# A change to a kernel

A Trainium2 kernel in raw Bass. Each change is traced through the code before it is run; then its result is given, and at the end why.

## The inputs

From the reference program:

~~~python
kernel_name = 'mk_perceiver_d1_seqx_r2_2ac3cc'
~~~

The reference program's inputs, by name, type and shape:

~~~text
x: float32 [8, 64, 512]
ctx_1024: float32 [8, 512, 512]
L0_xattn_Wq: float32 [512, 512]
L0_xattn_bq: float32 [512]
L0_xattn_Wk: float32 [512, 512]
L0_xattn_bk: float32 [512]
L0_xattn_Wv: float32 [512, 512]
L0_xattn_bv: float32 [512]
L0_xattn_Wo: float32 [512, 512]
L0_xattn_bo: float32 [512]
L0_attn_w_qkv: float32 [512, 1536]
L0_attn_proj_matrix: float32 [16, 32, 128]
L0_attn_w_out: float32 [512, 512]
L0_attn_b_out: float32 [512]
L0_ffn_gate_w: float32 [16, 512]
L0_ffn_Wg: float32 [16, 1024, 512]
L0_ffn_Wu: float32 [16, 1024, 512]
L0_ffn_Wd: float32 [16, 512, 1024]
L0_ffn_Ws_g: float32 [1024, 512]
L0_ffn_Ws_u: float32 [1024, 512]
L0_ffn_Ws_d: float32 [512, 1024]
~~~

## The kernel

This version passes the check below. Parts that the changes do not touch are left out, as marked.

~~~python
from contextlib import ExitStack
import numpy as np
import concourse.bass as bass
from concourse import mybir
F32 = mybir.dt.float32
F32R = mybir.dt.float32r
U32 = mybir.dt.uint32
ALU = mybir.AluOpType
ACT = mybir.ActivationFunctionType
AX = mybir.AxisListType
P = 128
B, L, S, D = 8, 64, 512, 512
H, HD, FEAT = 16, 32, 128
E, CAP, FF = 16, 8, 1024
TOK = B * L
NT = TOK // P
KT = D // P
NS = S // P
NF = FF // P
HPT = P // HD
PAIRS = H // 2
SLOTS = B * CAP
KVW = 48
LGW = 32
EPS = 1e-5
BANK = 512
def perceiver_block(nc, x_d, ctx_d, wq_d, bq_d, wk_d, bk_d, wv_d, bv_d, wo_d, bo_d, wqkv_d, proj_d,
                    wout_d, bout_d, gate_d, wg_d, wu_d, wd_d, wsg_d, wsu_d, wsd_d, out_d):
    main = ExitStack()
    with main:
        def sb(stack, name, shape, dt=F32):
            return stack.enter_context(nc.sbuf_tensor(name, shape, dt))
        def sem(name):
            return main.enter_context(nc.semaphore(name))
        x = sb(main, "x", [P, NT, D])
        xn_hi = sb(main, "xn_hi", [P, KT, TOK], F32R)
        ident = sb(main, "ident", [P, P])
# ... lines 38 to 48 left out
        w_qkv = sb(early, "w_qkv", [P, KT, 3 * D])
        cross = ExitStack()
        w_o = sb(cross, "w_o", [P, KT, D])
# ... lines 52 to 63 left out
        first = ExitStack()
        wq_lo = sb(first, "wq_lo", [P, KT, D], F32R)
        first.close()
        probs_T = sb(cross, "probs_T", [P, 2, 2, NS, P])
        o_T = sb(cross, "o_T", [P, KT, TOK])
# ... lines 69 to 75 left out
        xn_lo_cross = sb(cross, "xn_lo_cross", [P, KT, TOK], F32R)
        wq_hi = sb(cross, "wq_hi", [P, KT, D], F32R)
        cross.close()
        xn_cross, wk_raw = probs[:, 0:KT], probs[:, KT:2 * KT]
# ... lines 80 to 83 left out
        first = ExitStack()
        xn_lo = sb(first, "xn_lo", [P, KT, TOK], F32R)
# ... lines 86 to 88 left out
        v_bd = sb(linear, "v_bd", [P, NT, H, 2, KVW])
        rows = ExitStack()
        att = sb(rows, "att", [P, NT, D])
        att_T = sb(rows, "att_T", [P, KT, TOK])
# ... lines 93 to 96 left out
        first = ExitStack()
        xn_lin = sb(first, "xn_lin", [P, NT, D])
        first.close()
        proj_lo = sb(linear, "proj_lo", [P, PAIRS, 2, FEAT], F32R)
        w_out = sb(linear, "w_out", [P, KT, D])
        first = ExitStack()
        proj_twice = sb(first, "proj_twice", [P, PAIRS, FEAT])
        first.close()
        relus = sb(linear, "relus", [P, 3, BANK])
        exps = sb(linear, "exps", [P, 3, BANK])
# ... lines 107 to 128 stand in the diff
        eo_slot = sb(first, "eo_slot", [P, B, D])
        first.close()
        first = ExitStack()
# ... lines 132 to 138 left out
        first = ExitStack()
# ... lines 140 to 159 left out
        first = ExitStack()
# ... lines 161 to 163 left out
        first = ExitStack()
        hid_lo = sb(first, "hid_lo", [P, 2, BANK], F32R)
        first.close()
        first = ExitStack()
# ... lines 168 to 178 left out
        first = ExitStack()
        hid_hi = sb(first, "hid_hi", [P, 2, BANK], F32R)
        first.close()
        first = ExitStack()
# ... lines 183 to 194 left out
        first = ExitStack()
        xr_lo = sb(first, "xr_lo", [P, NT, D], F32R)
        first.close()
        xn_moe = sb(route, "xn_moe", [P, NT, D])
# ... lines 199 to 213 left out
        ps = main.enter_context(nc.psum_tensor("ps", [P, 8, BANK], F32))
        def bank(n):
            return ps[:, n, :]
# ... lines 217 to 219 left out
        ctx_in, wqkv_in, wo_in, wout_in, rows_in = (sem(f"{n}_in") for n in ("ctx", "wqkv", "wo", "wout", "rows"))
# ... lines 221 to 227 left out
        stats_done, std_done, xn_done = sem("stats_done"), sem("std_done"), sem("xn_done")
        xnT_ps = sem("xnT_ps")
        w_hi, w_split, wv_split, wq_split = sem("w_hi"), sem("w_split"), sem("wv_split"), sem("wq_split")
        ctx_hi_done, ctx_split = sem("ctx_hi_done"), sem("ctx_split")
        k_ps, k_done, v_ps, v_done = sem("k_ps"), sem("k_done"), sem("v_ps"), sem("v_done")
        q_ps, q_done, bias_scaled = sem("q_ps"), sem("q_done"), sem("bias_scaled")
        score_ps, max_done, exp_done, inv_done, prob_done = (
            sem("score_ps"), sem("max_done"), sem("exp_done"), sem("inv_done"), sem("prob_done"))
        pT_ps = sem("pT_ps")
# ... lines 237 to 243 stand in the diff
        vbd_zero = sem("vbd_zero")
        feat_ps, fexp_done, frelu_done, feat_done = (
            sem("feat_ps"), sem("fexp_done"), sem("frelu_done"), sem("feat_done"))
# ... lines 247 to 262 left out
        y_ps, y_done, out_sent = sem("y_ps"), sem("y_done"), sem("out_sent")
        PROJ, TRANS, AV = (0, 1), ((2, 3), (5, 6)), 4
        SCORE = (5, 6, 7, 2, 5, 6, 7, 3)
# ... lines 266 to 272 stand in the diff
        ATT_BANK = (0, 1, 2, 7)
        LIN_ORDER = [("p", 8, 0), ("k", 0, 0), ("k", 0, 1), ("p", 9, 0), ("k", 0, 2), ("k", 0, 3), ("p", 10, 0), ("p", 11, 0)]
        for ahead, behind in ((("k", 1), ("kv", 0)), (("k", 2), ("kv", 1)), (("k", 3), ("kv", 2)),
                              (("q", 0), ("kv", 3))):
            for r in range(4):
                LIN_ORDER += [(*ahead, r), (*behind, r)]
# ... lines 279 to 284 left out
        QKV_BY = [("dve",)] * 4 + [("act", "dve")] * 4 + [("dve",)] * 4
        SHARED = [("s", i) for i in range(NF)]
        ITEMS, REST = SHARED[:1], SHARED[1:]
# ... lines 288 to 311 left out
        STRIPES = (B - 1, *range(B - 1))
# ... lines 313 to 315 left out
            row = SLOTS * (e % 2) + CAP * b
            queue.dma_start(eo_slot[CAP * e:CAP * (e + 1), b, :], eo_of(e)[row:row + CAP, :]).then_inc(eo_sent[e % 2], 16)
# ... lines 318 to 326 stand in the diff
            for dt in range(KT):
                sp.dma_start(wk_raw[:, dt], wk_d[:, dt]).then_inc(wk_in[dt], 16)
                sp.dma_start(ctx_raw[:, dt], ctx_d[0, :, dt]).then_inc(ctx0_in[dt], 16)
            for tile, src in ((bias_k, bk_d), (bias_q, bq_d), (bias_v, bv_d)):
                sp.dma_start(tile[:], src).then_inc(bias_in, 16)
            sp.dma_start(wv_raw[:], wv_d).then_inc(wv_in, 16)
            sp.dma_start(x[:], x_d.rearrange("(t p) d -> p t d", p=P)).then_inc(x_in, 16)
            sp.dma_start(wq_raw[:], wq_d).then_inc(wq_in, 16)
            sp.dma_start(bo_rows[:], bo_d.partition_broadcast(P)).then_inc(rows_in, 16)
            with sp.Fori(1, B) as b:
                sp.wait_ge(ctx_split, b + KT - 1)
                sp.dma_start(ctx_raw[:], ctx_d[b]).then_inc(ctx_in, 16)
            sp.dma_start(w_o[:], wo_d).then_inc(wo_in, 16)
            sp.dma_start(w_qkv[:], wqkv_d).then_inc(wqkv_in, 16)
            sp.wait_ge(x_done, NT)
            sp.dma_start(bout_rows[:], bout_d.partition_broadcast(P)).then_inc(rows_in, 16)
            for q in range(4):
                sp.dma_start(proj_twice[HD * q:HD * (q + 1)], proj_d[q % 2]).then_inc(proj_in, 16)
# ... lines 345 to 352 stand in the diff
            sp.dma_start(w_u0[:], wu_d[0]).then_inc(wu_in[0], 16)
            sp.dma_start(w_d0[:], wd_d[0]).then_inc(wd_in[0], 16)
            sp.dma_start(ws_d[:], wsd_d).then_inc(wsd_in, 16)
            sp.wait_ge(att_done, 2 * NT)
            sp.dma_start(w_g0[:], wg_d[0]).then_inc(wg_in[0], 16)
            def expert_load(kind, e):
                tiles, src, arrived, used = {"g": (w_g, wg_d, wg_in, g_ps), "u": (w_u, wu_d, wu_in, u_ps),
                                             "d": (w_d, wd_d, wd_in, down_ps)}[kind]
                if e >= 2:
                    n = AT["e", e - 2]
                    sp.wait_ge(used, downs_upto(n) if kind == "d" else n + 1)
                sp.dma_start(tiles[e % 2][:], src[e]).then_inc(arrived[e % 2], 16)
            expert_load("g", 1)
            expert_load("u", 1)
            sp.wait_ge(slot_ps, 2 * KT)
# ... lines 368 to 373 left out
            sp.wait_ge(g_ps, AT["s", NF - 2] + 1)
            for e in range(LATE, E - 1):
                sp.wait_ge(eo_done, e + 1)
                for b in range(B if e < E - 2 else B // 2):
                    send_row(sp, e, b)
            for t in range(NT):
                sp.wait_ge(y_done, t + 1)
                sp.dma_start(out_d[P * t:P * (t + 1), :], x[:, t, :]).then_inc(out_sent, 16)
            sp.wait_ge(out_sent, 16 * NT)
        @block.gpsimd
        def _(pool):
            pool.memset(ident[:], 0.0).then_inc(consts, 1)
# ... lines 386 to 390 left out
            for hh in range(HPT):
                pool.memset(head_mask[HD * hh:HD * (hh + 1), hh % 2:hh % 2 + 1], 1.0).then_inc(consts, 1)
            pool.wait_ge(consts, 4 + HPT)
            pool.affine_select(out=ident[:], in_=ident[:], compare_op=ALU.not_equal, fill=1.0, base=0,
                               pattern=[[-1, P]], channel_multiplier=1).then_inc(consts, 1)
            def add_row_bias(i, row_bias):
                pool.wait_ge(xn_done, NT * (i + 1))
                for t in range(NT):
# ... lines 399 to 416 stand in the diff
            pool.tensor_copy(expert_of[:], ident[0:E, 0:E].unsqueeze(2).to_broadcast([E, E, CAP])).then_inc(expert_map, 1)
            pool.wait_ge(slot_ps, 2 * KT)
            pool.memset(give_last_T[:], 0.0).then_inc(last_T_zero, 1)
        @block.scalar
        def _(act):
            def ln_std(k, tiles=range(NT)):
                for t in tiles:
                    act.wait_ge(stats_done, NT * k + t + 1)
                    act.activation(std[:, t:t + 1], var_eps[:, t:t + 1], ACT.Sqrt).then_inc(std_done, 1)
            def xn_high_tile(t):
                toks = slice(P * t, P * (t + 1))
                act.wait_ge(xnT_ps, 2 * KT + t + 1)
                act.copy(xn_hi[:, :, toks], bank(ROW_BANK + t).rearrange("p (k c) -> p k c", k=KT)).then_inc(xn_hi_done, 1)
            def rows_high(tiles):
# ... lines 431 to 440 stand in the diff
            def first_high():
                for dt in range(KT):
                    act.wait_ge(wk_in[dt], 16)
                    act.copy(wk_hi[:, dt], wk_raw[:, dt]).then_inc(w_hi, 1)
                    act.wait_ge(ctx0_in[dt], 16)
                    act.copy(ctx_hi[:, 0, dt], ctx_raw[:, dt]).then_inc(ctx_hi_done, 1)
            def v_out(b, st):
                act.wait_ge(v_ps, b * NS + st + 1)
                act.copy(v_s[:, st, :], bank(PROJ[st % 2])).then_inc(v_done, 1)
# ... lines 450 to 453 left out
            def q_out(ht):
                act.wait_ge(q_ps, ht + 1)
                act.activation(q_T[:, ht, :], bank(Q_BANK[ht]), ACT.Identity,
                               bias=bias_q_scaled[:, ht:ht + 1], scale=HD ** -0.5).then_inc(q_done, 1)
            def probs_T_out(b, tiles=range(KT)):
                for ht in tiles:
                    act.wait_ge(pT_ps, b * PAIRS + 2 * ht + 1)
                    act.copy(probs_T[:, ht % 2, 0].rearrange("p s c -> p (s c)"), bank(TRANS[ht % 2][0])).then_inc(pT_done[0], 1)
            def exponent(b, p):
                act.wait_ge(max_done, b * PAIRS + p + 1)
                act.activation(probs[:, p, :], bank(SCORE[p]), ACT.Exp, bias=neg_max[:, p:p + 1], scale=1.0,
                               accum_out=row_sum[:, p:p + 1]).then_inc(exp_done, 1)
# ... lines 466 to 473 left out
            for dt in range(KT):
                act.copy(wv_hi[:, dt], wv_raw[:, dt]).then_inc(w_hi, 1)
            act.wait_ge(bias_in, 48)
            ln_std(0, (0, 1))
            act.wait_ge(wq_in, 16)
            for dt in range(KT):
                act.copy(wq_hi[:, dt], wq_raw[:, dt]).then_inc(w_hi, 1)
            for ht in range(KT):
                k_out(0, ht, first=True)
            ln_std(0, (2, 3))
# ... lines 484 to 490 stand in the diff
            q_out(0)
            for p in range(GROUP - 1):
                exponent(0, p)
            q_out(2)
            for p in range(GROUP - 1, PAIRS):
                exponent(0, p)
            def step(b, par, more=True):
# ... lines 498 to 502 left out
                probs_T_out(b - 1, (0, 1))
                k_out(b, 3)
                probs_T_out(b - 1, (2, 3))
                values_and_exponents(b)
            with act.Fori(1, B - 1, 2) as b:
# ... lines 508 to 529 stand in the diff
            act.wait_ge(proj_in, 64)
# ... lines 531 to 541 stand in the diff
                    act.wait_ge(feat_ps, u + 1)
                    act.activation(exps[:, u % 3, :], bank(u % 3), ACT.Exp).then_inc(fexp_done, 1)
                    if act_relus(u):
                        act.activation(relus[:, u % 3, :], bank(u % 3), ACT.Relu).then_inc(frelu_done, 1)
                    u += 1
                elif kind == "kv":
                    if w % 2 == 0:
                        act.wait_ge(kv_ps, w + 1)
                        act.copy(kv[:, r, HPT * i:HPT * (i + 1), :],
                                 ps[:, 3, 0:HPT * 2 * KVW].rearrange("p (h c) -> p h c", h=HPT)).then_inc(kv_done[0], 1)
# ... lines 552 to 554 left out
            for dt in (0, 2):
                act.wait_ge(attT_ps, dt + 1)
                act.copy(att_T[:, dt, :], bank(ATT_BANK[dt])).then_inc(attT_act, 1)
            def shared_high_gu(i):
# ... lines 559 to 561 left out
                act.copy(ws_g_hi[:], ws_g[:, g_stripe(i)]).then_inc(ws_hi_done, 1)
                act.copy(ws_u_hi[:], ws_u[:, i]).then_inc(ws_hi_done, 1)
            def shared_high_d(i):
                if i:
                    act.wait_ge(down_ps, downs_upto(AT["s", i - 1]))
                act.copy(ws_d_hi[:], ws_d[:, i, :]).then_inc(ws_hi_done, 1)
# ... lines 568 to 643 left out
        def _(dve):
# ... lines 645 to 649 left out
            def ln_stats(t):
                link(dve.bn_stats(stats[:, t, :], x[:, t, :]))
                link(dve.bn_aggr(mean_var[:, t, :], stats[:, t, :]))
                dve.tensor_scalar(var_eps[:, t:t + 1], mean_var[:, t, 1:2], EPS, None, ALU.add).then_inc(stats_done, 1)
            def ln_rows(k, t, xn):
                r, v, w = rstd[:, t:t + 1], var_eps[:, t:t + 1], newton[:, t:t + 1]
                dve.wait_ge(std_done, NT * k + t + 1)
                link(dve.reciprocal(r, std[:, t:t + 1]))
                link(dve.scalar_tensor_tensor(out=w, in0=r, scalar=r, in1=v, op0=ALU.mult, op1=ALU.mult))
                link(dve.tensor_scalar(w, w, -0.5, 1.5, ALU.mult, ALU.add))
# ... lines 660 to 685 stand in the diff
                                  ALU.subtract).then_inc(ctx_split, 1)
            def w_low(n, lo, raw, hi):
                dve.wait_ge(w_hi, n)
                dve.tensor_tensor(lo, raw, hi.bitcast(F32), ALU.subtract).then_inc(w_split, 1)
            def first_low():
                for dt in range(KT):
                    w_low(dt + 1, wk_lo[:, dt], wk_raw[:, dt], wk_hi[:, dt])
                    dve.wait_ge(ctx_hi_done, dt + 1)
                    dve.tensor_tensor(ctx_lo[:, 0, dt], ctx_raw[:, dt], ctx_hi[:, 0, dt].bitcast(F32),
                                      ALU.subtract).then_inc(ctx_split, 1)
            def q_out(ht):
                dve.wait_ge(q_ps, ht + 1)
                dve.tensor_scalar(q_T[:, ht, :], bank(Q_BANK[ht]), bias_q[:, ht:ht + 1], HD ** -0.5,
                                  ALU.add, ALU.mult).then_inc(q_done, 1)
            def probs_T_out(b, tiles=range(KT)):
                for ht in tiles:
                    dve.wait_ge(pT_ps, b * PAIRS + 2 * ht + 2)
                    dve.tensor_copy(probs_T[:, ht % 2, 1].rearrange("p s c -> p (s c)"), bank(TRANS[ht % 2][1])).then_inc(pT_done[1], 1)
            def o_out(b):
                dve.wait_ge(o_ps, b * KT + KT)
                dve.tensor_tensor(o_T[:, :, bass.ds(b * L, L)],
                                  bank(AV)[:, 0:KT * L].rearrange("p (t l) -> p t l", l=L),
                                  bias_v[:].unsqueeze(2).to_broadcast([P, KT, L]), ALU.add).then_inc(o_done, 1)
            def normalise(b, p):
                dve.wait_ge(exp_done, b * PAIRS + p + 1)
# ... lines 711 to 728 left out
            for dt in range(KT):
                dve.wait_ge(w_hi, KT + dt + 1)
                dve.tensor_tensor(wv_lo[:, dt], wv_raw[:, dt], wv_hi[:, dt].bitcast(F32), ALU.subtract).then_inc(wv_split, 1)
            dve.wait_ge(bias_in, 48)
            dve.tensor_scalar(bias_q_scaled[:], bias_q[:], HD ** -0.5, None, ALU.mult).then_inc(bias_scaled, 1)
            dve.wait_ge(x_in, 16)
            ln_stats(0)
            ln_stats(1)
            ln_rows(0, 0, xn_cross)
            ln_rows(0, 1, xn_cross)
            ln_stats(2)
            ln_stats(3)
            ln_rows(0, 2, xn_cross)
            ln_rows(0, 3, xn_cross)
# ... lines 743 to 749 stand in the diff
            normalise(0, 0)
            normalise(0, 1)
# ... lines 752 to 755 left out
            for p in range(GROUP, PAIRS):
                normalise(0, p)
            def step(b, par, more=True):
                if more:
                    ctx_low(b + 1, 1 - par)
                probs_T_out(b - 1)
                o_out(b - 1)
                softmax(b)
            with dve.Fori(1, B - 1, 2) as b:
# ... lines 765 to 778 stand in the diff
                    rows, to = slice(64 * pr, 64 * (pr + 1)), slice(64 * (1 - pr), 64 * (2 - pr))
                    highs[0] += 1
                    dve.wait_ge(high_done, highs[0])
# ... lines 782 to 803 stand in the diff
                    dve.wait_ge(fexp_done, u + 1)
                    dst = k_feat[i % 2][:, r, :] if kind == "k" else q_feat[:, 4 * i + r, :]
                    if kind == "k" and i >= 2:
                        dve.wait_ge(kv_ps, NT * (i - 1))
                    if act_relus(u):
                        dve.wait_ge(frelu_done, sum(act_relus(v) for v in range(u + 1)))
                        dve.scalar_tensor_tensor(out=dst, in0=exps[:, u % 3, :], scalar=1.0,
                                                 in1=relus[:, u % 3, :], op0=ALU.min,
                                                 op1=ALU.add).then_inc(feat_done, 1)
                    else:
                        link(dve.tensor_scalar(exps[:, u % 3, :], exps[:, u % 3, :], 1.0, None, ALU.min))
                        dve.scalar_tensor_tensor(out=dst, in0=bank(u % 3), scalar=0.0, in1=exps[:, u % 3, :],
                                                 op0=ALU.max, op1=ALU.add).then_inc(feat_done, 1)
# ... lines 817 to 819 left out
                elif kind == "kv":
                    if w % 2:
                        dve.wait_ge(kv_ps, w + 1)
                        dve.tensor_copy(kv[:, r, HPT * i:HPT * (i + 1), :],
                                        ps[:, 4, 0:HPT * 2 * KVW].rearrange("p (h c) -> p h c", h=HPT)).then_inc(kv_done[1], 1)
# ... lines 825 to 843 left out
            for dt in (1, 3):
                dve.wait_ge(attT_ps, dt + 1)
                dve.tensor_copy(att_T[:, dt, :], bank(ATT_BANK[dt])).then_inc(attT_dve, 1)
            def shared_low_gu(i):
                g = g_stripe(i)
                for j, (lo, raw, hi) in enumerate(((ws_g_lo[:, g], ws_g[:, g], ws_g_hi), (ws_u_lo[:, i], ws_u[:, i], ws_u_hi))):
                    dve.wait_ge(ws_hi_done, 3 * i + j + 1)
                    dve.tensor_tensor(lo, raw, hi[:].bitcast(F32), ALU.subtract).then_inc(ws_split, 1)
            def shared_low_d(i):
                dve.wait_ge(ws_hi_done, 3 * i + 3)
                dve.tensor_tensor(ws_d_lo[:, i, :], ws_d[:, i, :], ws_d_hi[:].bitcast(F32), ALU.subtract).then_inc(ws_split, 1)
            dve.wait_ge(gate_hi_done, 1)
# ... lines 856 to 862 stand in the diff
                for t in tiles:
                    dve.wait_ge(xr_hi_done, t + 1)
                    dve.tensor_tensor(xr_lo[:, t, :], xn_moe[:, t, :], xr_hi[t].bitcast(F32), ALU.subtract).then_inc(xr_split, 1)
# ... lines 866 to 873 left out
            def hidden_low(n):
                dve.wait_ge(hid_hi_done, shared_before(n) + 1)
                dve.tensor_tensor(hid_lo[:, side(n), :], hid[:, side(n), :], hid_hi[:, side(n), :].bitcast(F32),
                                  ALU.subtract).then_inc(hid_split, 1)
            def item_sum(n, tiles=range(NT)):
                kind, i = ITEMS[n][:2]
                if kind == "s":
                    if shared_before(n):
                        dve.wait_ge(sx_done, NT * shared_before(n) + tiles[0])
                    for t in tiles:
                        dve.wait_ge(down_ps, downs_upto(n) - NT + t + 1 + (n == LAST_SHARED and t >= NT // 2))
                        dve.tensor_tensor(x[:, t, :], bank(shared_down_bank(n, t)), x[:, t, :], ALU.add).then_inc(sx_done, 1)
                elif n == LAST:
                    dve.wait_ge(down_ps, downs_upto(n))
                    dve.tensor_copy(hid[64:P, side(n), :], ps[64:P, 6 + side(n), :]).then_inc(last_done[1], 1)
# ... lines 889 to 975 left out
            for t in range(NT):
                dve.wait_ge(y_ps, t + 1)
# ... lines 978 to 991 stand in the diff
                    for i, (a, c) in enumerate(((l_hi, r_hi), (l_hi, r_lo), (l_lo, r_hi))):
                        ins = pe.matmul(dst, a(dt), c(dt), start=(dt == 0 and i == 0), stop=(dt == KT - 1 and i == 2))
                return ins
            def first_keys():
                for dt in range(KT):
                    pe.wait_ge(w_split, dt + 1)
                    pe.wait_ge(ctx_split, dt + 1)
                    for ht in range(KT):
                        cols = slice(P * ht, P * (ht + 1))
# ... lines 1001 to 1005 left out
            def project_k(b, par, tiles=range(KT)):
                pe.wait_ge(ctx_split, b + KT)
                for ht in tiles:
                    if ht >= 2:
                        pe.wait_ge(k_done, b * KT + ht - 1)
                    else:
                        pe.wait_ge(v_done, b * NS + ht - 1)
                    cols = slice(P * ht, P * (ht + 1))
# ... lines 1014 to 1016 left out
            def project_v(b, par, st, first=False):
# ... lines 1018 to 1023 left out
                cols = slice(P * st, P * (st + 1))
                product3(bank(PROJ[st % 2]),
                         (lambda dt: ctx_hi[:, par, dt, cols], lambda dt: ctx_lo[:, par, dt, cols]),
                         (lambda dt: wv_hi[:, dt, :], lambda dt: wv_lo[:, dt, :])).then_inc(v_ps, 1)
# ... lines 1028 to 1035 left out
            def values_and_scores(b, par):
                for g in range(2):
                    pe.wait_ge(k_done, b * KT + 2 * g + 2)
                    if g == 0:
                        pe.wait_ge(exp_done, b * PAIRS)
                    else:
                        pe.wait_ge(exp_done, b * PAIRS + GROUP - 1)
# ... lines 1043 to 1045 left out
            def probs_transpose(b, ht):
                if ht == 0:
                    pe.wait_ge(exp_done, b * PAIRS + PAIRS)
# ... lines 1049 to 1062 stand in the diff
                        cols = slice(P * ht + HD * j, P * ht + HD * (j + 1))
                        ins = pe.matmul(ps[HD * j:HD * (j + 1), AV, L * ht:L * (ht + 1)], v_s[:, st, cols],
                                        probs_T[:, ht % 2, pr, st, L * side:L * (side + 1)],
                                        start=(st == 0), stop=(st == NS - 1), skip_group_check=True)
                ins.then_inc(o_ps, 1)
            def attention(b):
                pe.wait_ge(v_done, b * NS + NS)
                attend(b, 0)
                attend(b, 1)
                probs_transpose(b, 2)
                probs_transpose(b, 3)
                attend(b, 2)
                attend(b, 3)
            pe.wait_ge(consts, HPT + 5)
            first_keys()
# ... lines 1078 to 1084 stand in the diff
                for dt in range(KT):
                    if ht == 0:
                        pe.wait_ge(wq_split, dt + 1)
                        pe.wait_ge(xn_split, dt + 1)
                    for i, (w, c) in enumerate(((wq_hi, xn_hi), (wq_hi, xn_lo_cross), (wq_lo, xn_hi))):
                        ins = pe.matmul(bank(Q_BANK[ht]), w[:, dt, cols], c[:, dt, :],
                                        start=(dt == 0 and i == 0), stop=(dt == KT - 1 and i == 2))
                ins.then_inc(q_ps, 1)
            pe.wait_ge(xn_split, 2)
# ... lines 1094 to 1098 left out
            pe.wait_ge(v_done, NS)
# ... lines 1100 to 1102 left out
            pe.wait_ge(exp_done, GROUP - 1)
            score_group(0, 1)
            def step(b, par):
                project_k(b, par, range(KT - 1))
                probs_transpose(b - 1, 0)
                probs_transpose(b - 1, 1)
                project_k(b, par, (KT - 1,))
                attention(b - 1)
# ... lines 1111 to 1160 stand in the diff
                    qkv_project(i)
# ... lines 1162 to 1169 stand in the diff
                        for pr in range(2):
                            for part in range(2):
                                ins = pe.matmul(ps[:, u % 3, 2 * FEAT * pr:2 * FEAT * (pr + 1)],
                                                kl_halves[:, i, pr, P * r:P * (r + 1)],
                                                proj_parts[part][:, 2 * i + pr].rearrange("p h f -> p (h f)"),
                                                start=(part == 0), stop=(part == 1))
                    else:
                        for part in range(2):
                            ins = pe.matmul(bank(u % 3), proj_parts[part][:, 2 * i + r // 2, r % 2, :],
                                            ql_halves[:, i, r // 2, :], start=(part == 0), stop=(part == 1))
                    ins.then_inc(feat_ps, 1)
                    u += 1
                elif kind == "kv":
# ... lines 1183 to 1190 stand in the diff
                                        v_bd[:, r, HPT * i + hh].rearrange("p u c -> p (u c)"), start=True, stop=True)
                    ins.then_inc(kv_ps, 1)
                    w += 1
# ... lines 1194 to 1206 left out
            for t in range(NT):
                pe.wait_ge(att_done, NT + t + 1)
                for dt in range(KT):
                    ins = pe.transpose(ps[:, ATT_BANK[dt], P * t:P * (t + 1)], att[:, t, P * dt:P * (dt + 1)], ident[:])
# ... lines 1211 to 1214 left out
            pe.wait_ge(wout_in, 16)
            def moe_transpose(t):
                pe.wait_ge(xn_done, 2 * NT + t + 1)
# ... lines 1218 to 1224 stand in the diff
                if 2 <= n < LAST and not is_expert(n - 2):
                    pe.wait_ge(sx_done, NT * shared_before(n - 2) + 2)
                if is_expert(n):
# ... lines 1228 to 1234 left out
                else:
                    i = ITEMS[n][1]
                    hi, lo = shared_parts
# ... lines 1238 to 1434 left out
~~~

## The check

Each version is built for the chip and then run in the instruction-level simulator with its race detector on. The run must end, and the outputs must be finite and agree with the reference within bounds. A version can fail by a data race, a semaphore race, a deadlock, NaN or inf, wrong values, a read of memory that it has not written, or a refusal by the build. The simulator fills memory that was never written with NaN and refuses most reads of bytes that still belong to an earlier tile.

## Change 1, to the kernel above

~~~diff
--- before.py
+++ after.py
@@ -107,22 +107,29 @@
         den = sb(linear, "den", [P, 8, 8])
         den_inv = sb(linear, "den_inv", [P, 8, 8])
         first = ExitStack()
-        wqkv_hi = sb(first, "wqkv_hi", [P, KT, 3 * D], F32R)
+        wlk_hi = sb(first, "wlk_hi", [P, KT, D], F32R)
+        wlk_lo = sb(first, "wlk_lo", [P, KT, D], F32R)
+        wlq_hi = sb(first, "wlq_hi", [P, KT, D], F32R)
+        wlq_lo = sb(first, "wlq_lo", [P, KT, D], F32R)
         first.close()
         q_feat = sb(linear, "q_feat", [P, H, TOK])
         first = ExitStack()
-        wqkv_lo = sb(first, "wqkv_lo", [P, KT, 3 * D], F32R)
+        sb(first, "kv_gap", [P, KT, D])
+        wlv_hi = sb(first, "wlv_hi", [P, KT, D], F32R)
+        wlv_lo = sb(first, "wlv_lo", [P, KT, D], F32R)
         first.close()
         kv = sb(linear, "kv", [P, NT, H, 2 * KVW])
         linear.close()
         early.close()
         proj_parts = (proj_hi, proj_lo)
-        def qkv_cols(part):
-            if part < 4:
-                return slice(0, KT), slice(D + P * part, D + P * (part + 1))
-            if part < 8:
-                return slice(part - 4, part - 3), slice(2 * D, 3 * D)
-            return slice(0, KT), slice(P * (part - 8), P * (part - 7))
+        def qkv_weights(i):
+            if i < 4:
+                return w_qkv[:, i, 2 * D:3 * D], wlv_hi[:, i, :], wlv_lo[:, i, :]
+            raw, hi, lo = (D, wlk_hi, wlk_lo) if i < 8 else (0, wlq_hi, wlq_lo)
+            cols = slice(P * (i % 4), P * (i % 4 + 1))
+            return w_qkv[:, :, raw + cols.start:raw + cols.stop], hi[:, :, cols], lo[:, :, cols]
+        QKV_ORDER = (4, 5, 6, 0, 1, 2, 3, 7, 8, 9, 10, 11)
+        QKV_AT = {n: i + 1 for i, n in enumerate(QKV_ORDER)}
         moe = ExitStack()
         first = ExitStack()
         sb(first, "stripe_gap", [P, D])
@@ -237,7 +244,7 @@
         pT_done = [sem("pT_done_act"), sem("pT_done_dve")]
         o_ps, o_done = sem("o_ps"), sem("o_done")
         xbias_done, res_ps, x_done = sem("xbias_done"), sem("res_ps"), sem("x_done")
-        qkv_hi_done, qkv_lo_dve, qkv_lo_pool = sem("qkv_hi_done"), sem("qkv_lo_dve"), sem("qkv_lo_pool")
+        qkv_hi_done, qkv_lo_done = sem("qkv_hi_done"), sem("qkv_lo_done")
         xn_hi_done, xn_split = sem("xn_hi_done"), sem("xn_split")
         qkv_ps, high_done, qkv_act, qkv_dve = sem("qkv_ps"), sem("high_done"), sem("qkv_act"), sem("qkv_dve")
         proj_hi_done, proj_split = sem("proj_hi_done"), sem("proj_split")
@@ -266,7 +273,7 @@
         GROUP = PAIRS // 2
         FIRST_K = 4
         Q_BANK = (3, 4, 0, 1)
-        LN_BANK, RES_BANK = (2, 4), (0, 0)
+        LN_BANK, RES_BANK = 2, ((7, 0, 1, 7), (0, 1, 2, 3))
         ROW_BANK = 4
         LOGIT_T_BANK, LOGIT_BANK, GATHER_BANK = 2, 3, (2, 3, 6, 7)
         BY_DVE = (5, 7)
@@ -318,9 +325,13 @@
         def gathered(g):
             return bank(GATHER_BANK[g % 4]).rearrange("p (t e s) -> p t e s", t=2, e=E)
         def qkv_bank(n):
-            return n % 4 if n < 8 else n - 4
+            return n if n < 8 else n - 4
         def qkv_count(n, who):
-            return sum(who in by for by in QKV_BY[:n + 1])
+            return sum(who in QKV_BY[m] for m in QKV_ORDER[:QKV_AT[n]])
+        def rows_copied(b, ht, pr):
+            if b == B - 1:
+                return pT_done[0], (B - 1) * KT + 2 * ht + pr + 1
+            return pT_done[pr], b * KT + ht + 1
         block = main.enter_context(nc.Block())
         @block.sync
         def _(sp):
@@ -345,8 +356,7 @@
             sp.dma_start(w_out[:], wout_d).then_inc(wout_in, 16)
             sp.wait_ge(xbias_done, 2 * NT)
             sp.dma_start(gate[:], gate_d).then_inc(gate_in, 16)
-            sp.wait_ge(qkv_lo_dve, KT)
-            sp.wait_ge(qkv_lo_pool, 2 * KT)
+            sp.wait_ge(qkv_lo_done, 3 * KT)
             sp.dma_start(ws_g[:], wsg_d).then_inc(wsg_in, 16)
             sp.wait_ge(kv_ps, NT * KT)
             sp.dma_start(ws_u[:], wsu_d).then_inc(wsu_in, 16)
@@ -399,18 +409,20 @@
                     pool.tensor_tensor(x[:, t, :], x[:, t, :], row_bias[:], ALU.add).then_inc(xbias_done, 1)
             pool.wait_ge(rows_in, 16)
             add_row_bias(0, bo_rows)
-            pool.wait_ge(xn_done, 2 * NT)
+            def weights_low(parts):
+                for i in parts:
+                    raw, hi, lo = qkv_weights(i)
+                    pool.wait_ge(qkv_hi_done, i + 1)
+                    pool.tensor_tensor(lo, raw, hi.bitcast(F32), ALU.subtract).then_inc(qkv_lo_done, 1)
+            weights_low(range(4))
+            pool.wait_ge(v_ps, B * NS)
             pool.memset(v_bd[:], 0.0).then_inc(vbd_zero, 1)
             pool.wait_ge(vbd_zero, 1)
             for par in range(2):
                 rows = slice(L * par, L * (par + 1))
                 pool.memset(v_bd[rows, :, :, par, HD:HD + 1], 1.0).then_inc(vbd_zero, 1)
             pool.wait_ge(vbd_zero, 3)
-            for part in range(4, 12):
-                tiles, cols = qkv_cols(part)
-                pool.wait_ge(qkv_hi_done, part + 1)
-                pool.tensor_tensor(wqkv_lo[:, tiles, cols], w_qkv[:, tiles, cols],
-                                   wqkv_hi[:, tiles, cols].bitcast(F32), ALU.subtract).then_inc(qkv_lo_pool, 1)
+            weights_low(range(4, 12))
             pool.wait_ge(rows_in, 32)
             add_row_bias(1, bout_rows)
             pool.wait_ge(res_ps, 2 * NT)
@@ -431,10 +443,13 @@
                 for t in tiles:
                     act.wait_ge(xn_done, 2 * NT + t + 1)
                     act.copy(xr_hi[t], xn_moe[:, t, :]).then_inc(xr_hi_done, 1)
-            def xn_high(k):
+            def xn_high():
                 for dt in range(KT):
-                    act.wait_ge(xnT_ps, KT * k + dt + 1)
-                    act.copy(xn_hi[:, dt, :], bank(LN_BANK[k] + dt)).then_inc(xn_hi_done, 1)
+                    act.wait_ge(xnT_ps, dt + 1)
+                    act.copy(xn_hi[:, dt, :], bank(LN_BANK + dt)).then_inc(xn_hi_done, 1)
+            def xn_high_linear(t):
+                act.wait_ge(xnT_ps, KT + t + 1)
+                act.copy(xn_hi[:, :, P * t:P * (t + 1)], bank(t).rearrange("p (k c) -> p k c", k=KT)).then_inc(xn_hi_done, 1)
             def ctx_high(b, par):
                 act.wait_ge(ctx_in, b * 16)
                 act.copy(ctx_hi[:, par], ctx_raw[:]).then_inc(ctx_hi_done, 1)
@@ -484,7 +499,7 @@
             act.wait_ge(wv_split, KT)
             for st in range(NS - 1):
                 v_out(0, st)
-            xn_high(0)
+            xn_high()
             v_out(0, NS - 1)
             ctx_high(1, 1)
             act.wait_ge(bias_scaled, 1)
@@ -508,22 +523,42 @@
                 step(b, 1)
                 step(b + 1, 0)
             step(B - 1, 1, more=False)
-            probs_T_out(B - 1)
+            def last_probs_T_out(ht):
+                for pr in range(2):
+                    act.wait_ge(pT_ps, (B - 1) * PAIRS + 2 * ht + pr + 1)
+                    act.copy(probs_T[:, ht % 2, pr].rearrange("p s c -> p (s c)"), bank(TRANS[ht % 2][pr])).then_inc(pT_done[0], 1)
             def qkv_high(parts):
-                for part in parts:
-                    tiles, cols = qkv_cols(part)
-                    act.copy(wqkv_hi[:, tiles, cols], w_qkv[:, tiles, cols]).then_inc(qkv_hi_done, 1)
+                for i in parts:
+                    raw, hi, lo = qkv_weights(i)
+                    act.copy(hi, raw).then_inc(qkv_hi_done, 1)
             def heads_high(n, halves, ht):
-                act.wait_ge(qkv_ps, n + 1)
+                act.wait_ge(qkv_ps, QKV_AT[n])
                 for pr in range(2):
                     rows = slice(64 * pr, 64 * (pr + 1))
                     act.copy(halves[rows, ht, pr, :], ps[rows, qkv_bank(n), :]).then_inc(high_done, 1)
-            ln_std(1)
-            act.wait_ge(x_done, NT)
+            def values_out(n):
+                act.wait_ge(qkv_ps, QKV_AT[n])
+                act.wait_ge(vbd_zero, 3)
+                act.copy(v_bd[0:L, n - 4, :, 0, 0:HD],
+                         ps[0:L, qkv_bank(n), :].rearrange("p (h c) -> p h c", c=HD)).then_inc(qkv_act, 1)
             act.wait_ge(wqkv_in, 16)
             qkv_high(range(4))
-            xn_high(1)
+            ln_std(1, (0,))
+            last_probs_T_out(0)
+            ln_std(1, (1,))
+            last_probs_T_out(1)
+            ln_std(1, (2,))
+            last_probs_T_out(2)
+            last_probs_T_out(3)
+            for t in range(NT - 1):
+                xn_high_linear(t)
+            act.wait_ge(o_ps, B * KT)
             qkv_high(range(4, 8))
+            ln_std(1, (3,))
+            values_out(4)
+            values_out(5)
+            xn_high_linear(NT - 1)
+            values_out(6)
             for n in range(4):
                 heads_high(n, kl_halves, n)
                 qkv_high((8 + n,))
@@ -531,11 +566,7 @@
             for i in range(2):
                 act.activation(proj_hi[:, :, i, :], proj_twice[:], ACT.Identity,
                                scale=head_mask[:, i:i + 1]).then_inc(proj_hi_done, 1)
-            for n in range(4, 8):
-                act.wait_ge(qkv_ps, n + 1)
-                act.wait_ge(vbd_zero, 3)
-                act.copy(v_bd[0:L, n - 4, :, 0, 0:HD],
-                         ps[0:L, n % 4, :].rearrange("p (h c) -> p h c", c=HD)).then_inc(qkv_act, 1)
+            values_out(7)
             u = w = 0
             for kind, i, r in LIN_ORDER:
                 if kind in "kq":
@@ -660,26 +691,28 @@
                 link(dve.tensor_tensor(r, r, w, ALU.mult))
                 dve.tensor_scalar(xn[:, t, :], x[:, t, :], mean_var[:, t, 0:1], r,
                                   ALU.subtract, ALU.mult).then_inc(xn_done, 1)
-            def residual_ln(k, xn, ahead_of_last=None):
-                for t in range(NT):
-                    if ahead_of_last and t == NT - 1:
-                        ahead_of_last()
-                    dve.wait_ge(xbias_done, NT * (k - 1) + t + 1)
-                    dve.wait_ge(res_ps, NT * (k - 1) + t + 1)
-                    dve.tensor_tensor(x[:, t, :], bank(RES_BANK[k - 1] + t), x[:, t, :], ALU.add).then_inc(x_done, 1)
-                    dve.wait_ge(x_done, NT * (k - 1) + t + 1)
-                    ln_stats(t)
-                    ln_rows(k, t, xn)
+            def residual_ln(k, t, xn):
+                dve.wait_ge(xbias_done, NT * (k - 1) + t + 1)
+                dve.wait_ge(res_ps, NT * (k - 1) + t + 1)
+                dve.tensor_tensor(x[:, t, :], bank(RES_BANK[k - 1][t]), x[:, t, :], ALU.add).then_inc(x_done, 1)
+                dve.wait_ge(x_done, NT * (k - 1) + t + 1)
+                ln_stats(t)
+                ln_rows(k, t, xn)
             def xn_low_tile(t):
                 toks = slice(P * t, P * (t + 1))
                 dve.wait_ge(xn_hi_done, 2 * KT + t + 1)
                 dve.tensor_tensor(xn_lo_moe[:, :, toks], bank(ROW_BANK + t).rearrange("p (k c) -> p k c", k=KT),
                                   xn_hi[:, :, toks].bitcast(F32), ALU.subtract).then_inc(xn_split, 1)
-            def xn_low(k, lo):
+            def xn_low():
                 for dt in range(KT):
-                    dve.wait_ge(xn_hi_done, KT * k + dt + 1)
-                    dve.tensor_tensor(lo[:, dt, :], bank(LN_BANK[k] + dt), xn_hi[:, dt, :].bitcast(F32),
+                    dve.wait_ge(xn_hi_done, dt + 1)
+                    dve.tensor_tensor(xn_lo_cross[:, dt, :], bank(LN_BANK + dt), xn_hi[:, dt, :].bitcast(F32),
                                       ALU.subtract).then_inc(xn_split, 1)
+            def xn_low_linear(t):
+                toks = slice(P * t, P * (t + 1))
+                dve.wait_ge(xn_hi_done, KT + t + 1)
+                dve.tensor_tensor(xn_lo[:, :, toks], bank(t).rearrange("p (k c) -> p k c", k=KT),
+                                  xn_hi[:, :, toks].bitcast(F32), ALU.subtract).then_inc(xn_split, 1)
             def ctx_low(b, par):
                 dve.wait_ge(ctx_hi_done, b + KT)
                 dve.tensor_tensor(ctx_lo[:, par], ctx_raw[:], ctx_hi[:, par].bitcast(F32),
@@ -743,7 +776,7 @@
             for dt in range(KT):
                 dve.wait_ge(w_hi, 2 * KT + dt + 1)
                 dve.tensor_tensor(wq_lo[:, dt], wq_raw[:, dt], wq_hi[:, dt].bitcast(F32), ALU.subtract).then_inc(wq_split, 1)
-            xn_low(0, xn_lo_cross)
+            xn_low()
             ctx_low(1, 1)
             q_out(1)
             maxima(0, 0)
@@ -765,14 +798,13 @@
                 step(b, 1)
                 step(b + 1, 0)
             step(B - 1, 1, more=False)
-            probs_T_out(B - 1)
+            for t in range(NT - 1):
+                residual_ln(1, t, xn_lin)
+            xn_low_linear(0)
             o_out(B - 1)
-            residual_ln(1, xn_lin)
-            def qkv_low(part):
-                tiles, cols = qkv_cols(part)
-                dve.wait_ge(qkv_hi_done, part + 1)
-                dve.tensor_tensor(wqkv_lo[:, tiles, cols], w_qkv[:, tiles, cols],
-                                  wqkv_hi[:, tiles, cols].bitcast(F32), ALU.subtract).then_inc(qkv_lo_dve, 1)
+            xn_low_linear(1)
+            xn_low_linear(2)
+            residual_ln(1, NT - 1, xn_lin)
             highs = [0]
             def heads_low(n, halves, ht):
                 for pr in range(2):
@@ -782,22 +814,23 @@
                     ins = dve.tensor_tensor(halves[to, ht, pr, :], ps[rows, qkv_bank(n), :],
                                             halves[rows, ht, pr, :].bitcast(F32), ALU.subtract)
                 ins.then_inc(qkv_dve, 1)
-            qkv_low(0)
-            xn_low(1, xn_lo)
+            def values_out(n):
+                dve.wait_ge(qkv_ps, QKV_AT[n])
+                dve.wait_ge(vbd_zero, 3)
+                dve.tensor_copy(v_bd[L:P, n - 4, :, 1, 0:HD],
+                                ps[L:P, qkv_bank(n), :].rearrange("p (h c) -> p h c", c=HD)).then_inc(qkv_dve, 1)
+            values_out(4)
+            values_out(5)
+            xn_low_linear(NT - 1)
+            values_out(6)
             for n in range(4):
-                if n < 3:
-                    qkv_low(n + 1)
                 heads_low(n, kl_halves, n)
+            values_out(7)
             for i in range(2):
                 dve.wait_ge(proj_hi_done, i + 1)
                 dve.scalar_tensor_tensor(out=proj_lo[:, :, i, :], in0=proj_twice[:], scalar=head_mask[:, i:i + 1],
                                          in1=proj_hi[:, :, i, :].bitcast(F32), op0=ALU.mult,
                                          op1=ALU.subtract).then_inc(proj_split, 1)
-            for n in range(4, 8):
-                dve.wait_ge(qkv_ps, n + 1)
-                dve.wait_ge(vbd_zero, 3)
-                dve.tensor_copy(v_bd[L:P, n - 4, :, 1, 0:HD],
-                                ps[L:P, n % 4, :].rearrange("p (h c) -> p h c", c=HD)).then_inc(qkv_dve, 1)
             u = w = a = 0
             for kind, i, r in LIN_ORDER:
                 if kind in "kq":
@@ -856,7 +889,10 @@
             dve.tensor_tensor(gate_lo[:], gate[:], gate_hi[:].bitcast(F32), ALU.subtract).then_inc(gate_split, 1)
             shared_low_gu(0)
             shared_low_d(0)
-            residual_ln(2, xn_moe, lambda: xn_low_tile(0))
+            for t in range(NT - 1):
+                residual_ln(2, t, xn_moe)
+            xn_low_tile(0)
+            residual_ln(2, NT - 1, xn_moe)
             for t in range(1, NT):
                 xn_low_tile(t)
             def rows_low(tiles):
@@ -978,14 +1014,20 @@
                 dve.tensor_tensor(x[:, t, :], bank(Y_BANK[t]), x[:, t, :], ALU.add).then_inc(y_done, 1)
         @block.tensor
         def _(pe):
-            def ln_transpose(k, xn):
+            def ln_transpose():
                 for t in range(NT):
-                    pe.wait_ge(xn_done, NT * k + t + 1)
+                    pe.wait_ge(xn_done, t + 1)
                     for dt in range(KT):
-                        ins = pe.transpose(ps[:, LN_BANK[k] + dt, P * t:P * (t + 1)], xn[:, t, P * dt:P * (dt + 1)],
+                        ins = pe.transpose(ps[:, LN_BANK + dt, P * t:P * (t + 1)], xn_cross[:, t, P * dt:P * (dt + 1)],
                                            ident[:])
                         if t == NT - 1:
                             ins.then_inc(xnT_ps, 1)
+            def linear_transpose(t):
+                pe.wait_ge(xn_done, NT + t + 1)
+                pe.wait_ge(x_done, min(t + 2, NT))
+                for dt in range(KT):
+                    ins = pe.transpose(ps[:, t, P * dt:P * (dt + 1)], xn_lin[:, t, P * dt:P * (dt + 1)], ident[:])
+                ins.then_inc(xnT_ps, 1)
             def product3(dst, lhs, rhs):
                 (l_hi, l_lo), (r_hi, r_lo) = lhs, rhs
                 for dt in range(KT):
@@ -1049,14 +1091,14 @@
                 for pr in range(2):
                     pe.wait_ge(prob_done, b * PAIRS + 2 * ht + pr + 1)
                     if ht >= 2:
-                        pe.wait_ge(pT_done[pr], b * KT + ht - 1)
+                        pe.wait_ge(*rows_copied(b, ht - 2, pr))
                     for st in range(NS):
                         ins = pe.transpose(ps[:, TRANS[ht % 2][pr], P * st:P * (st + 1)],
                                            probs[:, 2 * ht + pr, P * st:P * (st + 1)], ident[:])
                     ins.then_inc(pT_ps, 1)
             def attend(b, ht):
                 for pr in range(2):
-                    pe.wait_ge(pT_done[pr], b * KT + ht + 1)
+                    pe.wait_ge(*rows_copied(b, ht, pr))
                 for st in range(NS):
                     for j in range(HPT):
                         pr, side = j // 2, (j + ht) % 2
@@ -1078,7 +1120,7 @@
             for st in range(NS - 1):
                 project_v(0, 0, st, first=True)
             pe.wait_ge(k_done, 2)
-            ln_transpose(0, xn_cross)
+            ln_transpose()
             project_v(0, 0, NS - 1, first=True)
             def project_q(ht):
                 cols = slice(P * ht, P * (ht + 1))
@@ -1111,50 +1153,63 @@
                 values_and_scores(b, par)
             for b in range(1, B):
                 step(b, b % 2)
+            def residual(k, t, rows_T, w, behind=None):
+                for dt in range(KT):
+                    if behind and dt == KT // 2:
+                        behind()
+                    ins = pe.matmul(bank(RES_BANK[k][t]), rows_T[:, dt, P * t:P * (t + 1)], w[:, dt, :],
+                                    start=(dt == 0), stop=(dt == KT - 1))
+                ins.then_inc(res_ps, 1)
+            def cross_residual(t):
+                pe.wait_ge(o_done, 2 * (t + 1))
+                residual(0, t, o_T, w_o)
+            pe.wait_ge(wo_in, 16)
+            pe.wait_ge(exp_done, B * PAIRS)
+            cross_residual(0)
+            pe.wait_ge(v_done, B * NS)
+            cross_residual(1)
             probs_transpose(B - 1, 0)
             probs_transpose(B - 1, 1)
-            attention(B - 1)
-            def residual(k, rows_T, w, behind=None):
-                for t in range(NT):
-                    for dt in range(KT):
-                        if behind and t == NT - 1 and dt == KT // 2:
-                            behind(1)
-                        ins = pe.matmul(bank(RES_BANK[k] + t), rows_T[:, dt, P * t:P * (t + 1)], w[:, dt, :],
-                                        start=(dt == 0), stop=(dt == KT - 1))
-                    ins.then_inc(res_ps, 1)
-                    if behind and t == 2:
-                        behind(0)
-            pe.wait_ge(o_done, B)
-            pe.wait_ge(wo_in, 16)
-            residual(0, o_T, w_o)
-            ln_transpose(1, xn_lin)
+            cross_residual(2)
+            attend(B - 1, 0)
+            attend(B - 1, 1)
+            probs_transpose(B - 1, 2)
+            probs_transpose(B - 1, 3)
+            linear_transpose(0)
+            linear_transpose(1)
+            attend(B - 1, 2)
+            attend(B - 1, 3)
+            linear_transpose(2)
+            cross_residual(3)
             def qkv_out(n):
                 if "act" in QKV_BY[n]:
                     pe.wait_ge(qkv_act, qkv_count(n, "act"))
                 if "dve" in QKV_BY[n]:
                     pe.wait_ge(qkv_dve, qkv_count(n, "dve"))
             def qkv_project(n):
-                if 4 <= n < 8:
+                if n >= 8:
                     qkv_out(n - 4)
-                if n < 4:
-                    pe.wait_ge(qkv_lo_dve, n + 1)
-                else:
-                    pe.wait_ge(qkv_lo_pool, 4 if n < 8 else n - 3)
-                w_part = wqkv_hi, wqkv_lo
+                pe.wait_ge(qkv_lo_done, 4 if 4 <= n < 8 else KT + n + 1 if n < 4 else n + 1)
+                pe.wait_ge(xn_split, KT + n - 3 if 4 <= n < 8 else KT + NT)
+                if n == 4:
+                    pe.wait_ge(o_done, B)
+                if n == 7:
+                    pe.wait_ge(x_done, NT)
+                w_part = (wlk_hi, wlk_lo) if n < 4 else (wlv_hi, wlv_lo) if n < 8 else (wlq_hi, wlq_lo)
                 xn_part = xn_hi, xn_lo
+                cols = slice(P * (n % 4), P * (n % 4 + 1))
                 for dt in range(KT):
-                    if n == 0:
-                        pe.wait_ge(xn_split, KT + dt + 1)
                     for i, (wi, xi) in enumerate(((0, 0), (0, 1), (1, 0))):
                         if 4 <= n < 8:
-                            a = xn_part[xi][:, dt, P * (n - 4):P * (n - 3)]
-                            c = w_part[wi][:, dt, 2 * D:3 * D]
+                            a, c = xn_part[xi][:, dt, cols], w_part[wi][:, dt, :]
                         else:
-                            a, c = w_part[wi][:, dt, qkv_cols(n)[1]], xn_part[xi][:, dt, :]
+                            a, c = w_part[wi][:, dt, cols], xn_part[xi][:, dt, :]
                         ins = pe.matmul(bank(qkv_bank(n)), a, c, start=(dt == 0 and i == 0), stop=(dt == KT - 1 and i == 2))
                 ins.then_inc(qkv_ps, 1)
-            for n in range(8):
+            for n in QKV_ORDER[:8]:
                 qkv_project(n)
+                if n == 5:
+                    linear_transpose(NT - 1)
             u = w = a = 0
             for kind, i, r in LIN_ORDER:
                 if kind == "p":
@@ -1162,8 +1217,8 @@
                 elif kind in "kq":
                     if u == 0:
                         pe.wait_ge(proj_split, 2)
-                    if u < 3 or (kind, r) == ("q", 0):
-                        qkv_out(4 + u if u < 3 else 8 + i)
+                    if u == 0 or (kind, r) == ("q", 0):
+                        qkv_out(7 if u == 0 else 8 + i)
                     if u >= 3:
                         pe.wait_ge(feat_done, u - 2)
                     if kind == "k":
@@ -1183,8 +1238,8 @@
                     pe.wait_ge(feat_done, 4 * i + r + 1)
                     if w >= 2:
                         pe.wait_ge(kv_done[w % 2], w // 2)
-                    else:
-                        qkv_out(7 + w)
+                    elif w:
+                        qkv_out(8)
                     for hh in range(HPT):
                         ins = pe.matmul(ps[:, 3 + w % 2, 2 * KVW * hh:2 * KVW * (hh + 1)],
                                         k_feat[i % 2][:, r, FEAT * hh:FEAT * (hh + 1)],
@@ -1218,7 +1273,10 @@
                 for dt in range(KT):
                     ins = pe.transpose(ps[:, ROW_BANK + t, P * dt:P * (dt + 1)], xn_moe[:, t, P * dt:P * (dt + 1)], ident[:])
                 ins.then_inc(xnT_ps, 1)
-            residual(1, att_T, w_out, moe_transpose)
+            for t in range(NT - 1):
+                residual(1, t, att_T, w_out)
+            moe_transpose(0)
+            residual(1, NT - 1, att_T, w_out, lambda: moe_transpose(1))
             moe_transpose(2)
             def item_up(n, weights, shared_parts, off, in_, done):
                 dst = 2 * (side(n)) + off
~~~

### Trace

1. The hunks, in order.
- Tiles: `wqkv_hi`/`wqkv_lo` become `wlk_hi`, `wlk_lo`, `wlq_hi`, `wlq_lo` (over `q_feat`) and `kv_gap`, `wlv_hi`, `wlv_lo` (over `kv`). `qkv_weights`, `QKV_ORDER` and `QKV_AT` are new.
- Semaphores: `qkv_lo_done` replaces `qkv_lo_dve` and `qkv_lo_pool`.
- Banks: `LN_BANK` is 2, `RES_BANK` is `((7, 0, 1, 7), (0, 1, 2, 3))`, and `qkv_bank(n)` is n below 8.
- Counts: `qkv_count` follows `QKV_ORDER`; `rows_copied` is new.
- sync: one wait, `qkv_lo_done` at 12.
- gpsimd: all low weight parts move here; the `v_bd` memset waits for `v_ps`.
- scalar: it copies both `pr` halves of the last transposed probabilities, and splits the linear rows per tile.
- vector: `residual_ln` becomes per tile; tiles 0 to 2 precede `o_out(B - 1)`, tile 3 follows `xn_low_linear(2)`.
- tensor: `linear_transpose`, `cross_residual` and a new tail order; the k/q/kv waits are renumbered.

2. Sizes. KT = 4 and D = 512, so each new tile takes 4*512*4 = 8192 bytes. Four make 32768, the size of `q_feat` (16*512*4). The gap and two tiles make 24576, the size of `kv` (4*16*96*4). The region does not grow. What lies under `wlv_hi` and `wlk_hi` during the cross phase depends on tile lines left out.

3. `rows_copied`. For b = 7 it returns `pT_done[0], (B - 1) * KT + 2 * ht + pr + 1`. Scalar adds 4 to `pT_done[0]` for each b from 0 to 6, which gives 28, then `last_probs_T_out` adds one for each (ht, pr). For ht = 0 the targets are 29 and 30; for ht = 3 they are 35 and 36. The counts agree. Is a `probs_T` slot overwritten before `attend` reads it? Copy ht = 2 waits for the transpose that PE issues after `attend(B - 1, 0)`, and the Trainium skill's TensorE page says that matmuls complete in program order. That closes it.

4. Banks of the early residuals. `cross_residual(0)` writes bank 7 behind `pe.wait_ge(exp_done, B * PAIRS)`, and scores 2 and 6 used bank 7, so their reads are over. `cross_residual(1)` writes bank 0 behind `v_done` at 32, when `PROJ` has been emptied. `cross_residual(2)` writes bank 1 under the same wait. `o_done` is wanted at 2, 4 and 6, and the vector engine's `step(B - 1)` has run `o_out(B - 2)`, which gives 7. These three can proceed.

5. Vector side for tiles 0 to 2. `residual_ln(1, t, xn_lin)` waits for `xbias_done` at t + 1 and `res_ps` at t + 1; the three residuals of step 4 supply `res_ps` = 3. Each call increments `x_done` once, so after t = 2 `x_done` is 3. The standard deviations come from scalar's `ln_std(1, (0,))`, `(1,)` and `(2,)`, which stand among `last_probs_T_out(0)`, `(1)` and `(2)`. The third needs `stats_done` 7, which needs only residual 2, issued on PE before `attend(B - 1, 0)`. No cycle is found there.

6. `linear_transpose(t)` on PE, with NT = 512 / 128 = 4. Its waits are `pe.wait_ge(xn_done, NT + t + 1)` and `pe.wait_ge(x_done, min(t + 2, NT))`.
- t = 0: `x_done` at 2. Bank 0 held residual 1, which is read at that count. Reached.
- t = 1: `x_done` at 3. Bank 1 held residual 2. Reached.
- t = 2: min(4, 4) = 4, so `x_done` at 4.
- t = 3: min(5, 4) = 4.

Can `x_done` reach 4 before the t = 2 transpose is issued?

7. The fourth increment comes from `residual_ln(1, NT - 1, xn_lin)`, whose add waits for `dve.wait_ge(res_ps, NT * (k - 1) + t + 1)`, that is `res_ps` at 4. The fourth `res_ps` increment is `cross_residual(3)`. PE's order is `attend(B - 1, 3)`, `linear_transpose(2)`, `cross_residual(3)`. PE therefore stands at `x_done` >= 4 in front of the one instruction group that could lead to it.

8. Could another increment of `x_done` help? The printed code increments it only in the add of `residual_ln`, and that function's own `dve.wait_ge(x_done, NT * (k - 1) + t + 1)` counts exactly one per tile. The k = 2 calls come later on the vector queue. An increment hidden elsewhere would break this count, since tile t would then not be awaited. None is printed.

9. Does the vector queue offer another way out? Its order is tiles 0, 1, 2, `xn_low_linear(0)`, `o_out(B - 1)`, `xn_low_linear(1)`, `xn_low_linear(2)`, then tile 3. `xn_low_linear(2)` waits for `xn_hi_done` at 4 + 3 = 7. Scalar's `xn_high_linear(2)` supplies that after `xnT_ps` at 7, which `linear_transpose(2)` supplies. So vector stands in front of tile 3 waiting for the same transpose. This is a second closing of the same cycle: even if only the `res_ps` wait were met, vector would not have issued the fourth add.

10. Do all engines come this far? PE passes `attend(B - 1, 2)` and `(3)` once copies 33 to 36 of `pT_done[0]` are made. Scalar reaches them after `ln_std(1, (2,))`, which step 5 supplies. `o_ps` then reaches its last count, vector makes `o_out(B - 1)`, and scalar stands in `xn_high_linear(2)`. The stall is the same on every schedule.

11. The remaining places, briefly. `QKV_ORDER` puts 4, 5, 6 first. `qkv_project(4)` waits for `qkv_lo_done` at 4, given by parts 0 to 3, which are `wlv`; n = 0 waits for 5, n = 3 for 8, n = 8 for 9, n = 11 for 12. These match gpsimd's order. `qkv_bank(4)` is bank 4, `AV`, guarded by `o_done` at 8. `qkv_bank(7)` is bank 7, guarded by `x_done` at 4. `heads_high` uses `QKV_AT[0]` = 4, which is the position of n = 0. `linear_transpose(3)` writes bank 3 after tile 3 and would be satisfiable there. All of these lie beyond the stall, apart from gpsimd's low parts 0 to 3.

12. Weighing. The cycle of steps 6 to 9 is certain: PE at `x_done` 4, `x_done` 4 behind `res_ps` 4, `res_ps` 4 behind PE. Possible overlaps of the new weight tiles with live cross tiles cannot be judged, because the layout lines are left out, and nothing printed shows one. The forecast is that the kernel hangs, with PE at `linear_transpose(2)`.

Verdict before the run: it deadlocks (chance of passing: 3 in 100).

### Result

The version deadlocked.

~~~text
DeadlockException: Deadlock detected!
simulate(): machine quiescent with 44 timeline(s) still parked — deadlock:
  core 0 I-1595: parked on SemWait { wait: SyncWait { sync_type: semaphore, id: 170, ant_name: Some("xn_hi_done"), wait_mode: sem_ge_imm, wait_value: Some(7), wait_reg: None }, receive_overhead_ns: 7 }
  core 0 I-250: parked on SemWait { wait: SyncWait { sync_type: semaphore, id: 168, ant_name: Some("qkv_hi_done"), wait_mode: sem_ge_imm, wait_value: Some(5), wait_reg: None }, receive_overhead_ns: 35 }
  core 0 I-4335: parked on SemWait { wait: SyncWait { sync_type: semaphore, id: 167, ant_name: Some("x_done"), wait_mode: sem_ge_imm, wait_value: Some(4), wait_reg: None }, receive_overhead_ns: 29 }
[cut]
~~~

## Trying a fix

Step 6 names the fault, and steps 7 to 9 close the cycle: I-4335 waits for `x_done` 4, which is PE at `linear_transpose(2)`, and I-1595 waits for `xn_hi_done` 7, which is vector at `xn_low_linear(2)`. Bank 2 held no residual, so the count may stop at 3.

~~~diff
--- before.py
+++ after.py
@@ -1025,5 +1025,5 @@
             def linear_transpose(t):
                 pe.wait_ge(xn_done, NT + t + 1)
-                pe.wait_ge(x_done, min(t + 2, NT))
+                pe.wait_ge(x_done, min(t + 2, NT - 1))
                 for dt in range(KT):
                     ins = pe.transpose(ps[:, t, P * dt:P * (dt + 1)], xn_lin[:, t, P * dt:P * (dt + 1)], ident[:])
~~~

`linear_transpose(2)` then needs only three vector adds. Banks 2 and 3 last held transposed probabilities, and `attend(B - 1, 2)` has already waited for copies 33 and 34. For t = 3, `xn_done` at 8 already follows the fourth add, and bank 7 keeps its own `x_done` wait in `qkv_project(7)`. The main risk is a second fault in the tail that never ran, above all an overlap of `wlk_hi` or `wlq_hi` resting on left-out layout lines. Chance of passing: 85 in 100.

The patched version passed the check.

The pass confirms that nothing else in the tail stops the check: tile 3, the last transpose and the q/k/v projections now run. The patched version was not run on a chip. The patch cures the fault and gives up no overlap and no part of the change. The overlap that the forecast feared, which rested on left-out layout lines, did not show in the check. At t = 2 and t = 3 the `xn_done` wait already implies the smaller `x_done` count.

## Why change 1 failed

The rule is from the code: a wait must not need an increment that depends, directly or through other engines, on an instruction that its own queue issues later. Before the change all four cross residuals stood ahead of `ln_transpose(1, xn_lin)`, which waited for `xn_done` alone and wrote banks 4 to 7, clear of residual banks 0 to 3.

A chip (not run) would hang too; the Trainium skill's page on debugging hangs lists unsatisfiable waits as a cause.

The trace in hindsight. The forecast was right. Step 6 decided it by evaluating `min(t + 2, NT)` as 4 at t = 2, and steps 7 and 9, which closed the cycle twice, hold. The question in step 2 of what lies under the new tiles, and the overlap doubt in step 12, rested on layout lines left out. The patched version keeps those tiles and passed, so the check found no fault in them. The same pass supports the counts of step 3, which lay before the stall, and those of step 11, most of which lay beyond it.

To carry over. When a change adds or moves a wait, or reorders work, on an in-order queue, evaluate each wait's count for every trip and check that no needed increment depends, directly or through other engines, on an instruction issued later on that queue. A clamped count such as `min(t + 2, NT)` must cover the reads that free the bank, unless another wait covers them; a larger count does harm to correctness where its increments depend on work behind the wait, as at t = 2 here.
